# A change to a kernel

A Trainium2 kernel in raw Bass. Each change is traced through the code before it is run; then its result is given, and at the end why.

## The inputs

From the reference program:

~~~python
kernel_name = 'mk_dlrm_tower_d1_rec_r8_6da897'
~~~

The reference program's inputs, by name, type and shape:

~~~text
dense_ctx: float32 [2048, 16]
ids: int32 [2048, 39]
tbl_0: float32 [125000, 16]
tbl_1: float32 [125000, 16]
tbl_2: float32 [1250, 16]
tbl_3: float32 [125000, 16]
tbl_4: float32 [1000, 16]
tbl_5: float32 [1250, 16]
tbl_6: float32 [12500, 16]
tbl_7: float32 [1000, 16]
tbl_8: float32 [1000, 16]
tbl_9: float32 [125000, 16]
tbl_10: float32 [1250, 16]
tbl_11: float32 [1250, 16]
tbl_12: float32 [12500, 16]
tbl_13: float32 [1000, 16]
tbl_14: float32 [12500, 16]
tbl_15: float32 [1000, 16]
tbl_16: float32 [125000, 16]
tbl_17: float32 [125000, 16]
tbl_18: float32 [12500, 16]
tbl_19: float32 [12500, 16]
tbl_20: float32 [125000, 16]
tbl_21: float32 [1000, 16]
tbl_22: float32 [12500, 16]
tbl_23: float32 [12500, 16]
tbl_24: float32 [125000, 16]
tbl_25: float32 [12500, 16]
tbl_26: float32 [12500, 16]
tbl_27: float32 [12500, 16]
tbl_28: float32 [1250, 16]
tbl_29: float32 [12500, 16]
tbl_30: float32 [1000, 16]
tbl_31: float32 [1250, 16]
tbl_32: float32 [12500, 16]
tbl_33: float32 [1250, 16]
tbl_34: float32 [1000, 16]
tbl_35: float32 [12500, 16]
tbl_36: float32 [1000, 16]
tbl_37: float32 [1000, 16]
tbl_38: float32 [125000, 16]
W_top1: float32 [272, 512]
b_top1: float32 [512]
W_top2: float32 [512, 256]
b_top2: float32 [256]
W_top3: float32 [256, 1]
L0_rec_w0: float32 [39, 39, 128]
L0_rec_w1: float32 [39, 64, 128]
L0_rec_w2: float32 [39, 64, 128]
L0_rec_b0: float32 [128]
L0_rec_b1: float32 [128]
L0_rec_b2: float32 [128]
~~~

## The kernel

This version passes the check below.

~~~python
from contextlib import ExitStack
import concourse.bass as bass
from concourse import mybir
P = 128
B = 2048
F = 39
D = 16
S = 128
HALF = S // 2
BT = B // P
LANES = 4
Q = D // LANES
CHUNK = LANES * P
CHUNKS = BT * Q
ROT = 3
ROWS0 = ROT * F
ROTATIONS = list(range((F + 1) // 2))
T0 = -(-len(ROTATIONS) // ROT)
ROWS = F + ROT * T0
T1 = (F + 1) // 2
I0 = (T0 + 1) // 2
TILES0 = [tuple(range(2 * j, min(2 * j + 2, T0))) for j in range(I0)]
I1 = T1 // 2
PRODS = 8
HIS = 6
LOS = 4
SPREAD_PLACE = 5
TRANSPOSE_PLACE = 13
STACK_PLACE = 19
STORE_PAIR = 4
GATHER_PLACE = 2
SUM_PLACE = 8
EARLY = 25
LAG = 5
H1 = 512
H2 = 256
DENSE = 16
M1 = H1 // P
M2 = H2 // P
NB = 512
VOCAB = [125000, 125000, 1250, 125000, 1000, 1250, 12500, 1000, 1000, 125000, 1250, 1250, 12500, 1000, 12500,
         1000, 125000, 125000, 12500, 12500, 125000, 1000, 12500, 12500, 125000, 12500, 12500, 12500, 1250,
         12500, 1000, 1250, 12500, 1250, 1000, 12500, 1000, 1000, 125000]
ALU = mybir.AluOpType
ACT = mybir.ActivationFunctionType
F32 = mybir.dt.float32
I32 = mybir.dt.int32
F32R = mybir.dt.float32r
WHOLE, V, G = "whole", "V", "G"
KINDS1 = [WHOLE, G, WHOLE, V, V, G, WHOLE, G, V, G]
KINDS2 = [G, V, G, WHOLE, V, WHOLE, G, V, G, G]
HEAD2 = 7
LAYER1 = [(1, j, kind) for j, kind in enumerate(KINDS1)]
LAYER0 = [(0, j, WHOLE) for j in range(I0)]
LAYER2 = [(2, j, kind) for j, kind in enumerate(KINDS2)]
HEAD, TAIL = LAYER2[:HEAD2], LAYER2[HEAD2:]
MID = "T0T0T00"
MIDDLE = [(TAIL if x == "T" else LAYER0)[MID[:i].count(x)] for i, x in enumerate(MID)]
ITEMS = LAYER1 + MIDDLE + HEAD
FIRST_ITEMS = LAYER1 + LAYER0 + HEAD
LAST_ITEMS = LAYER1 + TAIL + HEAD + TAIL
TWICE = len(TAIL)
def count(items, kinds):
    return sum(kind in kinds for _, _, kind in items)
NI = len(ITEMS)
NS = count(ITEMS, (V, G))
WHOLE1, WHOLE2 = ([j for _, j, kind in layer if kind == WHOLE] for layer in (LAYER1, LAYER2))
SPLIT1, SPLIT2 = ([j for _, j, kind in layer if kind != WHOLE] for layer in (LAYER1, LAYER2))
ALL = (WHOLE, V, G)
assert Q % 2 == 0 and NI % PRODS == 0 and NS * Q % HIS == 0 and NS * Q % LOS == 0 and len(TAIL) == 3
def wait_past(eng, sem, value):
    if not isinstance(value, int) or value > 0:
        eng.wait_ge(sem, value)
def before(c, kinds=ALL):
    start = count(LAYER0, kinds)
    if isinstance(c, int) and c == 0:
        return start
    return start + count(FIRST_ITEMS, kinds) + count(ITEMS, kinds) * (c - 1)
def items_of(c):
    if isinstance(c, int):
        return LAYER0 if c < 0 else FIRST_ITEMS if c == 0 else LAST_ITEMS if c == CHUNKS - 1 else ITEMS
    return ITEMS
def upto(c, k, kinds=ALL):
    own = count(items_of(c)[:k + 1], kinds)
    return own if isinstance(c, int) and c < 0 else before(c, kinds) + own
def at(c, layer, j, late=False):
    where = [k for k, item in enumerate(items_of(c)) if item[:2] == (layer, j)]
    return where[-1 if late else 0]
def place(items, k):
    return k - len(TAIL) if items is FIRST_ITEMS else k
def back(c, k, n, kinds=ALL):
    while True:
        for i in range(k - 1, -1, -1):
            n -= items_of(c)[i][2] in kinds
            if n == 0:
                return c, i
        if isinstance(c, int) and c < 0:
            return None
        c, k = c - 1, len(items_of(c - 1))
def dlrm_tower(nc, tables, ids, dense_t, ident, w0a, w0b, w1_whole, w2_whole, w_split, cin_bias, wt1, bt1,
               wt2, bt2, wt3, x0rows, logits, out):
    with ExitStack() as ctx:
        def sb(name, shape, dt=F32):
            return ctx.enter_context(nc.sbuf_tensor(name, shape, dt))
        def ps(name, shape, dt=F32):
            return ctx.enter_context(nc.psum_tensor(name, shape, dt))
        def sem(name):
            return ctx.enter_context(nc.semaphore(name))
        ident_sb = sb("ident_sb", [P, P])
        w0_sb = sb("w0_sb", [P, T0, S])
        w1_sb = sb("w1_sb", [P, 2 * len(WHOLE1), S])
        w2_sb = sb("w2_sb", [P, 2 * len(WHOLE2), S])
        w_hi = sb("w_hi", [P, NS, 2, S], F32R)
        w_lo = sb("w_lo", [P, NS, 2, S], F32R)
        cb_sb = sb("cb_sb", [P, 3])
        wt3_sb = sb("wt3_sb", [P, M2])
        bt1_sb = sb("bt1_sb", [P, M1])
        bt2_sb = sb("bt2_sb", [P, M2])
        ids_sb = sb("ids_sb", [P, F], I32)
        emb = sb("emb", [P, F, D])
        emb_rot = sb("emb_rot", [P, D, ROWS0])
        x0stack = sb("x0stack", [ROWS0, CHUNK])
        x0rot = sb("x0rot", [P, T0, CHUNK])
        x0rep = sb("x0rep", [P, TWICE + I1, 2, CHUNK])
        prod = sb("prod", [P, PRODS, 2, CHUNK])
        hi = sb("hi", [P, HIS, 2, CHUNK], F32R)
        lo = sb("lo", [P, LOS, 2, CHUNK], F32R)
        direct = sb("direct", [P, 2, 2, CHUNK])
        lanesum = sb("lanesum", [P, 2, CHUNK // 2])
        logit = sb("logit", [P, 2, P])
        ps_h = ps("ps_h", [P, 2, CHUNK])
        maps1 = ps("maps1", [P, CHUNK])
        maps2 = ps("maps2", [P, CHUNK])
        ps_z0 = ps("ps_z0", [P, CHUNK])
        ps_z1 = ps("ps_z1", [P, CHUNK])
        ps_z2 = ps("ps_z2", [P, CHUNK])
        ps_x = ps("ps_x", [P, CHUNK])
        stage0 = prod[:, 0:2, :, :].rearrange("p a b n -> p (a b n)")[:, 0:2 * T0 * S] \
            .rearrange("p (a g m) -> p a g m", a=2, m=S)
        stage = x0rep[:, 0:5, :, :].rearrange("p a b n -> p (a b n)")[:, 0:NS * 2 * S] \
            .rearrange("p (k g m) -> p k g m", g=2, m=S)
        once = x0rep[:, I1 - TWICE:I1, :, :].rearrange("p a b n -> p (a b n)")
        dense_sb = once[0:DENSE, 0:B]
        wt1_sb = once[:, B:B + 2 * H1].rearrange("p (k m) -> p k m", k=2)
        wt2_sb = x0rot[:, 0:2, :].rearrange("p a n -> p (a n)").rearrange("p (k m) -> p k m", k=M1)
        wt1d_sb = x0rot[0:DENSE, 2, 0:H1]
        all_logits = x0rep[:, 3:I1 - TWICE, :, :].rearrange("p a b n -> p (a b n)") \
            .rearrange("p (k n) -> p k n", k=2)
        hidden = x0rep[:, 0:3, :, :].rearrange("p a b n -> p (a b) n")
        y_sb = direct[0:1, :, :, :].rearrange("p a b n -> p (a b n)")
        ps_h1 = (ps_h[:, 0, :], ps_h[:, 1, :], maps1[:, :], maps2[:, :])
        s_ids = sem("s_ids")
        s_cin_w = sem("s_cin_w")
        s_mlp_c = sem("s_mlp_c")
        s_mlp_w = sem("s_mlp_w")
        s_spill = sem("s_spill")
        s_reload = sem("s_reload")
        s_store = sem("s_store")
        s_rot = sem("s_rot")
        s_rep = [sem(f"s_rep{j}") for j in range(I1)]
        s_gather = sem("s_gather")
        s_w0 = sem("s_w0")
        s_whi = sem("s_whi")
        s_wlo = sem("s_wlo")
        s_spread = sem("s_spread")
        s_xt = sem("s_xt")
        s_stack = sem("s_stack")
        s_prod = sem("s_prod")
        s_hi = sem("s_hi")
        s_lov = sem("s_lov")
        s_log = sem("s_log")
        s_used = sem("s_used")
        s_maps1 = sem("s_maps1")
        s_maps2 = sem("s_maps2")
        s_direct0 = sem("s_direct0")
        s_direct1 = sem("s_direct1")
        s_direct2 = sem("s_direct2")
        s_add = sem("s_add")
        s_sum = sem("s_sum")
        s_h1 = sem("s_h1")
        s_h1r = sem("s_h1r")
        s_h2 = sem("s_h2")
        s_h2r = sem("s_h2r")
        s_y = sem("s_y")
        s_yc = sem("s_yc")
        s_out = sem("s_out")
        CIN_LOADS = 7
        ADDS = 2 * Q
        block = ctx.enter_context(nc.Block())
        def pair(parity, j):
            return x0rep[:, j + (TWICE if parity and j >= HEAD2 else 0), :, :]
        def wait_lo(eng, c, k):
            kind = items_of(c)[k][2]
            eng.wait_ge(s_lov if kind == V else s_log, upto(c, k, (kind,)))
        def wait_split_free(eng, c, k, buffers):
            past = back(c, k, buffers, (V, G))
            if past:
                eng.wait_ge(s_used, upto(*past))
        def prod_slot(c, k):
            if isinstance(c, int) and c < 0:
                return k
            return (before(0 if isinstance(c, int) and c == 0 else 1) + k) % PRODS
        def split_slot(q, c, k, buffers):
            own = count(items_of(c)[:k], (V, G))
            return (before(c if isinstance(c, int) and c == 0 else Q + q, (V, G)) + own) % buffers
        def make_lo(eng, op, c, q, k, done):
            eng.wait_ge(s_hi, upto(c, k, (V, G)))
            wait_split_free(eng, c, k, LOS)
            op(lo[:, split_slot(q, c, k, LOS), :, :], prod[:, prod_slot(c, k), :, :],
               hi[:, split_slot(q, c, k, HIS), :, :].bitcast(F32),
               ALU.subtract).then_inc(done, 1)
        @block.sync
        def _(sp):
            def store_rows(n, parity):
                sp.wait_ge(s_stack, n + 1)
                sp.nop(nofuse=True)
                if not isinstance(n, int) or n > 1:
                    sp.wait_ge(s_prod, upto(n - 2, I1 - 1))
                    sp.nop(nofuse=True)
                for at_row, rows in ((0, F), (F, ROWS - F)):
                    sp.dma_start(x0rows[parity, at_row:at_row + rows, :], x0stack[0:rows, :]).then_inc(s_store, 16)
            def rotations(n, parity):
                sp.wait_ge(s_store, 32 * (n + 1))
                sp.nop(nofuse=True)
                if not isinstance(n, int) or n > 0:
                    c = n - 2
                    sp.wait_ge(s_prod, upto(c, at(c, 0, I0 - 1)))
                    sp.nop(nofuse=True)
                for i in range(ROT):
                    rows = x0rows[parity, i:i + 1, :]
                    tiles = bass.AP(rows.tensor, rows.offset, [[CHUNK, F], [ROT * CHUNK, T0], [1, CHUNK]])
                    sp.dma_start(x0rot[F * i:F * (i + 1), :, :], tiles).then_inc(s_rot, 16)
            def replicate(n, parity, then=False):
                c = n - 1
                for j in list(range(HEAD2, I1)) + list(range(HEAD2)):
                    if then and j == STORE_PAIR:
                        store_rows(n + 1, 1 - parity)
                    if (not isinstance(n, int) or n > 0) and (2, j) in [x[:2] for x in items_of(c)]:
                        sp.wait_ge(s_prod, upto(c, at(c, 2, j)))
                        sp.nop(nofuse=True)
                    for i in range(2):
                        rows = x0rows[parity, 4 * j + i:4 * j + i + 3:2, :]
                        sp.dma_start(pair(parity, j)[HALF * i:HALF * (i + 1), :, :],
                                     rows[None, :, :].broadcast_to([HALF, 2, CHUNK])).then_inc(s_rep[j], 16)
                if then:
                    rotations(n + 1, 1 - parity)
            def spill(t):
                sp.wait_ge(s_add, ADDS * (t + 1))
                sp.nop(nofuse=True)
                sp.dma_start(logits[:, :, bass.ds(P * t, P)], logit[:, :, :]).then_inc(s_spill, 16)
            def load_ids(t):
                sp.wait_ge(s_gather, 16 * F * t)
                sp.nop(nofuse=True)
                sp.dma_start(ids_sb[:, :], ids[bass.ds(t, 1), :, :].rearrange("o p f -> (o p) f")) \
                    .then_inc(s_ids, 16)
            def step(t, q):
                c = Q * t + q
                replicate(c + 1, (q + 1) % 2, items_of(c + 1) is not LAST_ITEMS)
            sp.dma_start(ids_sb[:, :], ids[0]).then_inc(s_ids, 16)
            for dst, src in ((stage, w_split.rearrange("p (k g) m -> p k g m", g=2)),
                             (stage0[:, 0, :, :], w0a), (stage0[:, 1, :, :], w0b),
                             (ident_sb[:, :], ident), (w1_sb[:, :, :], w1_whole),
                             (w2_sb[:, :, :], w2_whole), (cb_sb[:, :], cin_bias)):
                sp.dma_start(dst, src).then_inc(s_cin_w, 16)
            for dst, src in ((wt3_sb[:, :], wt3), (bt1_sb[:, :], bt1), (bt2_sb[:, :], bt2)):
                sp.dma_start(dst, src).then_inc(s_mlp_c, 16)
            load_ids(1)
            sp.wait_ge(s_wlo, 1)
            store_rows(0, 0)
            rotations(0, 0)
            replicate(0, 0, then=True)
            step(0, 0)
            step(0, 1)
            with sp.Fori(0, BT - 2) as t:
                load_ids(t + 2)
                for q in range(2, Q):
                    step(t, q)
                step(t + 1, 0)
                spill(t)
                step(t + 1, 1)
            for q in range(2, Q):
                step(BT - 2, q)
            step(BT - 1, 0)
            spill(BT - 2)
            for q in range(1, Q - 1):
                step(BT - 1, q)
            end = CHUNKS - 1
            sp.wait_ge(s_prod, upto(end, at(end, 2, I1 - 1)))
            sp.dma_start(dense_sb, dense_t).then_inc(s_mlp_w, 16)
            sp.dma_start(wt1_sb, wt1[0:2 * P, :].rearrange("(k p) m -> p k m", p=P)).then_inc(s_mlp_w, 16)
            sp.dma_start(wt1d_sb, wt1[2 * P:, :]).then_inc(s_mlp_w, 16)
            sp.dma_start(wt2_sb, wt2.rearrange("(k p) m -> p k m", p=P)).then_inc(s_mlp_w, 16)
            sp.wait_ge(s_spill, 16 * (BT - 1))
            sp.wait_ge(s_prod, upto(end, at(end, 2, HEAD2 - 1)))
            sp.dma_start(all_logits[:, :, 0:P * (BT - 1)], logits[:, :, 0:P * (BT - 1)]).then_inc(s_reload, 16)
            sp.wait_ge(s_yc, B // NB)
            sp.dma_start(out.rearrange("b o -> o b"), y_sb).then_inc(s_out, 16)
            sp.wait_ge(s_out, 16)
        @block.gpsimd
        def _(pool):
            def gather(t, fields):
                for f in fields:
                    pool.indirect_dma_start(
                        emb[:, f, :], None, tables[f][:, :],
                        bass.IndirectOffsetOnAxis(ap=ids_sb[:, f:f + 1], axis=0)).then_inc(s_gather, 16)
            def lane_sums(t, q):
                c, half = Q * t + q, CHUNK // 2
                r = direct[:, q % 2, :, :]
                pool.wait_ge(s_direct0, c + 1)
                pool.wait_ge(s_direct1, c + 1)
                pool.wait_ge(s_direct2, c + 1)
                done = ADDS * t + (2 * q - 1 if q else 0)
                wait_past(pool, s_add, done)
                if q == 0:
                    pool.tensor_tensor(lanesum[:, :, :], r[:, :, 0:half], r[:, :, half:], ALU.add) \
                        .then_inc(s_add, 1)
                    pool.wait_ge(s_add, done + 1)
                else:
                    pool.tensor_tensor(lanesum[:, :, :], lanesum[:, :, :], r[:, :, 0:half], ALU.add) \
                        .then_inc(s_add, 1)
                    pool.wait_ge(s_add, done + 1)
                    pool.tensor_tensor(lanesum[:, :, :], lanesum[:, :, :], r[:, :, half:], ALU.add) \
                        .then_inc(s_add, 1)
                    pool.wait_ge(s_add, done + 2)
                pool.sem_inc(s_sum, 1)
                if q == Q - 1:
                    last = isinstance(t, int) and t == BT - 1
                    if last:
                        pool.wait_ge(s_prod, upto(c, at(c, 2, HEAD2 - 1)))
                    else:
                        wait_past(pool, s_spill, 16 * t)
                    pool.tensor_tensor(all_logits[:, :, P * t:] if last else logit[:, :, :],
                                       lanesum[:, :, 0:P], lanesum[:, :, P:half], ALU.add).then_inc(s_add, 1)
            def step(t, q, tile=None, fields=()):
                c = Q * t + q
                items = items_of(c)
                mine = [k for k, (_, _, kind) in enumerate(items) if kind == G]
                start, summed = GATHER_PLACE if q == 2 else 0, SUM_PLACE
                fields = list(fields)
                for n, k in enumerate(mine):
                    if n == summed and (not isinstance(c, int) or c > 0):
                        lane_sums(*((t, q - 1) if q else (t - 1, Q - 1)))
                    if n == start and fields and not (isinstance(c, int) and c < 2):
                        pool.wait_ge(s_ids, 16 * (tile + 1))
                        pool.nop(nofuse=True)
                        pool.wait_ge(s_spread, ROT * tile)
                        pool.nop(nofuse=True)
                    make_lo(pool, pool.tensor_tensor, c, q, k, s_log)
                    if n >= start and fields:
                        take = -(-len(fields) // (len(mine) - n))
                        gather(tile, fields[:take])
                        fields = fields[take:]
                assert not fields
            quarters = [range(F * i // 4, F * (i + 1) // 4) for i in range(4)]
            pool.wait_ge(s_ids, 16)
            gather(0, range(F))
            pool.wait_ge(s_ids, 32)
            pool.wait_ge(s_spread, ROT)
            gather(1, range(EARLY))
            step(0, 0, 1, range(EARLY, (EARLY + F) // 2))
            step(0, 1, 1, range((EARLY + F) // 2, F))
            with pool.Fori(0, BT - 2) as t:
                step(t, 2, t + 2, quarters[0])
                step(t, 3, t + 2, quarters[1])
                step(t + 1, 0, t + 2, quarters[2])
                step(t + 1, 1, t + 2, quarters[3])
            step(BT - 2, 2)
            step(BT - 2, 3)
            for q in range(Q - 1):
                step(BT - 1, q)
            step(BT - 1, Q - 1)
            lane_sums(BT - 1, Q - 1)
        @block.vector
        def _(dve):
            def wait_prod_free(c, k):
                past = back(c, k, PRODS)
                if past is None:
                    return
                if items_of(past[0])[past[1]][2] == WHOLE:
                    dve.wait_ge(s_used, upto(*past))
                else:
                    wait_lo(dve, *past)
            def twice(x):
                return x[:, None, :].broadcast_to([P, 2, CHUNK])
            def rotate(n, j, slot):
                if j == 0:
                    dve.wait_ge(s_stack, n + 1)
                    dve.wait_ge(s_rot, 16 * ROT * (n + 1))
                tiles = len(TILES0[j])
                nc.vector.tensor_tensor(prod[0:ROWS0, slot, 0:tiles, :],
                                        x0stack[:, None, :].broadcast_to([ROWS0, tiles, CHUNK]),
                                        x0rot[0:ROWS0, 2 * j:2 * j + tiles, :], ALU.mult).then_inc(s_prod, 1)
            def product(c, q, k):
                layer, j, _ = items_of(c)[k]
                slot = prod_slot(c, k)
                wait_prod_free(c, k)
                if layer == 0:
                    rotate(c + 1, j, slot)
                    return
                chunk, parity, maps, made = c, q % 2, maps1, s_maps1
                if layer == 2:
                    maps, made = maps2, s_maps2
                    if j >= HEAD2 and k < at(c, 2, 0):
                        chunk, parity = c - 1, (q + 1) % 2
                if j == 0:
                    dve.wait_ge(made, 2 * (c + 1))
                dve.wait_ge(s_rep[j], 32 * (chunk + 1))
                nc.vector.tensor_tensor(prod[:, slot, :, :], pair(parity, j), twice(maps), ALU.mult) \
                    .then_inc(s_prod, 1)
            def step(t, q, late):
                c = Q * t + q
                items = items_of(c)
                for k, (layer, j, kind) in enumerate(items):
                    waits = items is LAST_ITEMS and (layer, j) == (2, 0)
                    while late and (late[0][3] <= k or waits):
                        ago, q1, k1, _ = late.pop(0)
                        make_lo(dve, nc.vector.tensor_tensor, c - ago, q1, k1, s_lov)
                    product(c, q, k)
                    if kind == V:
                        late.append((0, q, k, k + LAG))
                return [(ago + 1, q1, k1, due - len(items)) for ago, q1, k1, due in late]
            dve.wait_ge(s_cin_w, 16 * CIN_LOADS)
            nc.vector.tensor_tensor(w0_sb[:, :, :], stage0[:, 0, :, :], stage0[:, 1, :, :], ALU.add) \
                .then_inc(s_w0, 1)
            dve.wait_ge(s_whi, 1)
            nc.vector.tensor_tensor(w_lo[:, :, :, :], stage, w_hi[:, :, :, :].bitcast(F32),
                                    ALU.subtract).then_inc(s_wlo, 1)
            dve.wait_ge(s_w0, 1)
            for j in range(I0):
                rotate(0, j, j)
            late = []
            for q in range(Q):
                late = step(0, q, late)
            with dve.Fori(1, BT - 1) as t:
                for q in range(Q):
                    late = step(t, q, late)
            for q in range(Q):
                late = step(BT - 1, q, late)
            for _, q, k, _ in late:
                make_lo(dve, nc.vector.tensor_tensor, CHUNKS - 1, q, k, s_lov)
        @block.scalar
        def _(act):
            def spread(t):
                act.wait_ge(s_gather, 16 * F * (t + 1))
                wait_past(act, s_xt, Q * t)
                for i in range(ROT):
                    nc.scalar.activation(emb_rot[:, :, F * i:F * (i + 1)].rearrange("p d f -> p f d"),
                                         emb[:, :, :], ACT.Copy).then_inc(s_spread, 1)
            def stack_copy(n, made):
                act.wait_ge(s_xt, n + 1)
                wait_past(act, s_prod, made)
                wait_past(act, s_store, 32 * n)
                nc.scalar.activation(x0stack[:, :], ps_x[0:ROWS0, :], ACT.Copy).then_inc(s_stack, 1)
            def relu_maps(z, layer, rows, maps, contracted, done):
                act.wait_ge(s_used, contracted)
                for at in (0, HALF):
                    nc.scalar.activation(maps[at:at + HALF, :], z[rows:rows + HALF, :], ACT.Relu,
                                         bias=cb_sb[rows:rows + HALF, layer:layer + 1]).then_inc(done, 1)
            def relu_direct(z, layer, rows, parity, done):
                nc.scalar.activation(direct[rows:rows + HALF, parity, 0, :], z[rows:rows + HALF, :], ACT.Relu,
                                     bias=cb_sb[rows:rows + HALF, layer:layer + 1]).then_inc(done, 1)
            def relu2(c, parity, contracted):
                act.wait_ge(s_used, contracted)
                nc.scalar.activation(direct[:, parity, 1, :], ps_z2[:, :], ACT.Relu,
                                     bias=cb_sb[:, 2:3]).then_inc(s_direct2, 1)
            def round_hi(c, q, k):
                act.wait_ge(s_prod, upto(c, k))
                wait_split_free(act, c, k, HIS)
                nc.scalar.activation(hi[:, split_slot(q, c, k, HIS), :, :], prod[:, prod_slot(c, k), :, :],
                                     ACT.Copy).then_inc(s_hi, 1)
            def step(t, q):
                c = Q * t + q
                items = items_of(c)
                more, first = items is not LAST_ITEMS, items is FIRST_ITEMS
                ahead = more and items_of(c + 1) is not LAST_ITEMS
                head = at(c, 2, 0)
                for k, (layer, j, kind) in enumerate(items):
                    if k == head:
                        if not first:
                            act.wait_ge(s_prod, upto(c, at(c, 2, I1 - 1)))
                        relu_maps(ps_z1, 1, HALF, maps2, upto(c, I1 - 1), s_maps2)
                    if kind != WHOLE:
                        round_hi(c, q, k)
                    if k == SPREAD_PLACE and q == 2 and ahead:
                        spread(t + 1)
                    if k == place(items, STACK_PLACE) and ahead:
                        stack_copy(c + 2, upto(c, at(c, 0, I0 - 1)))
                    if k == head + 0:
                        relu_direct(ps_z1, 1, 0, q % 2, s_direct1)
                    if k == head + 5 and not first:
                        relu2(c - 1, (q + 1) % 2, upto(c, at(c, 2, I1 - 1)))
                    if k == head + 5 and more:
                        relu_maps(ps_z0, 0, 0, maps1, upto(c, at(c, 0, I0 - 1)), s_maps1)
                    if k == head + 6 and more:
                        wait_past(act, s_sum, c)
                        relu_direct(ps_z0, 0, HALF, (q + 1) % 2, s_direct0)
            act.wait_ge(s_cin_w, 16 * CIN_LOADS)
            nc.scalar.activation(w_hi[:, :, :, :], stage, ACT.Copy).then_inc(s_whi, 1)
            spread(0)
            stack_copy(0, 0)
            relu_maps(ps_z0, 0, 0, maps1, I0, s_maps1)
            relu_direct(ps_z0, 0, HALF, 0, s_direct0)
            stack_copy(1, I0)
            for q in range(Q):
                step(0, q)
            with act.Fori(1, BT - 1) as t:
                for q in range(Q):
                    step(t, q)
            for q in range(Q):
                step(BT - 1, q)
            end = CHUNKS - 1
            relu2(end, end % 2, upto(end, len(LAST_ITEMS) - 1))
            act.wait_ge(s_mlp_c, 16 * 3)
            def mlp(n):
                for m in range(M1):
                    act.wait_ge(s_h1, M1 * n + m + 1)
                    if m == 0:
                        wait_past(act, s_h2, M2 * n)
                    nc.scalar.activation(hidden[:, m, :], ps_h1[m], ACT.Relu,
                                         bias=bt1_sb[:, m:m + 1]).then_inc(s_h1r, 1)
                for m, z in enumerate((ps_z0, ps_z1)):
                    act.wait_ge(s_h2, M2 * n + m + 1)
                    if m == 0:
                        wait_past(act, s_y, n)
                    nc.scalar.activation(hidden[:, M1 + m, :], z[:, :], ACT.Relu,
                                         bias=bt2_sb[:, m:m + 1]).then_inc(s_h2r, 1)
                act.wait_ge(s_y, n + 1)
                nc.scalar.activation(y_sb[0:1, bass.ds(NB * n, NB)], ps_z2[0:1, :], ACT.Copy).then_inc(s_yc, 1)
            mlp(0)
            with act.Fori(1, B // NB) as n:
                mlp(n)
        @block.tensor
        def _(pe):
            def transposes(n, q):
                wait_past(pe, s_stack, n)
                for d in range(LANES):
                    last = nc.tensor.transpose(ps_x[0:ROWS0, P * d:P * (d + 1)],
                                               emb_rot[:, LANES * q + d, :], ident_sb[:, :])
                last.then_inc(s_xt, 1)
            def whole(item, slot, w, tiles, z, first, final, rows=P):
                pe.wait_ge(s_prod, item)
                for i, tile in enumerate(tiles):
                    last = nc.tensor.matmul(z[:, :], w[0:rows, tile, :], prod[0:rows, slot, i, :],
                                            start=first and i == 0, stop=final and i == len(tiles) - 1)
                last.then_inc(s_used, 1)
            def contract(c, q, k):
                layer, j, kind = items_of(c)[k]
                slot = prod_slot(c, k)
                z = (ps_z0, ps_z1, ps_z2)[layer]
                if j == 0:
                    wait_past(pe, (s_direct0, s_direct1, s_direct2)[layer], c + 1 if layer == 0 else c)
                if layer == 0:
                    whole(upto(c, k), slot, w0_sb, TILES0[j], z, j == 0, j == I0 - 1, ROWS0)
                    return
                if kind == WHOLE:
                    w, wholes = (w1_sb, WHOLE1) if layer == 1 else (w2_sb, WHOLE2)
                    tile = 2 * wholes.index(j)
                    whole(upto(c, k), slot, w, (tile, tile + 1), z, j == 0, j == I1 - 1)
                    return
                hi_slot, lo_slot = split_slot(q, c, k, HIS), split_slot(q, c, k, LOS)
                row = SPLIT1.index(j) if layer == 1 else len(SPLIT1) + SPLIT2.index(j)
                pe.wait_ge(s_hi, upto(c, k, (V, G)))
                for i in range(2):
                    for w in (w_lo, w_hi):
                        nc.tensor.matmul(z[:, :], w[:, row, i, :], hi[:, hi_slot, i, :],
                                         start=j == 0 and i == 0 and w is w_lo, stop=False)
                wait_lo(pe, c, k)
                for i in range(2):
                    last = nc.tensor.matmul(z[:, :], w_hi[:, row, i, :], lo[:, lo_slot, i, :],
                                            start=False, stop=j == I1 - 1 and i == 1)
                last.then_inc(s_used, 1)
            def step(t, q):
                c = Q * t + q
                items = items_of(c)
                ahead = items is not LAST_ITEMS and items_of(c + 1) is not LAST_ITEMS
                for k in range(len(items)):
                    if k == place(items, TRANSPOSE_PLACE) and ahead:
                        if q == Q - 2:
                            pe.wait_ge(s_spread, ROT * (t + 2))
                        transposes(c + 2, (q + 2) % Q)
                    contract(c, q, k)
            pe.wait_ge(s_cin_w, 16 * CIN_LOADS)
            pe.wait_ge(s_spread, ROT)
            for q in range(2):
                transposes(q, q)
            pe.wait_ge(s_w0, 1)
            for k in range(I0):
                contract(-1, 0, k)
            pe.wait_ge(s_wlo, 1)
            for q in range(Q):
                step(0, q)
            with pe.Fori(1, BT - 1) as t:
                for q in range(Q):
                    step(t, q)
            for q in range(Q):
                step(BT - 1, q)
            pe.wait_ge(s_mlp_c, 16 * 3)
            pe.wait_ge(s_mlp_w, 16 * 4)
            pe.wait_ge(s_reload, 16)
            pe.wait_ge(s_add, ADDS * BT)
            pe.wait_ge(s_direct2, CHUNKS)
            def mlp(n):
                cols = bass.ds(NB * n, NB)
                wait_past(pe, s_h1r, M1 * n)
                for m in range(M1):
                    ms = slice(P * m, P * (m + 1))
                    for k in range(2):
                        nc.tensor.matmul(ps_h1[m], wt1_sb[:, k, ms], all_logits[:, k, cols], start=k == 0, stop=False)
                    nc.tensor.matmul(ps_h1[m], wt1d_sb[:, ms], dense_sb[:, cols], start=False, stop=True) \
                        .then_inc(s_h1, 1)
                wait_past(pe, s_h2r, M2 * n)
                for m, z in enumerate((ps_z0, ps_z1)):
                    for k in range(M1):
                        pe.wait_ge(s_h1r, M1 * n + k + 1)
                        last = nc.tensor.matmul(z[:, :], wt2_sb[:, k, P * m:P * (m + 1)], hidden[:, k, :],
                                                start=k == 0, stop=k == M1 - 1)
                    last.then_inc(s_h2, 1)
                wait_past(pe, s_yc, n)
                for k in range(M2):
                    pe.wait_ge(s_h2r, M2 * n + k + 1)
                    last = nc.tensor.matmul(ps_z2[0:1, :], wt3_sb[:, k:k + 1], hidden[:, M1 + k, :],
                                            start=k == 0, stop=k == M2 - 1)
                last.then_inc(s_y, 1)
            mlp(0)
            with pe.Fori(1, B // NB) as n:
                mlp(n)
def kernel(**inputs):
    import numpy as np
    import concourse.bacc as bacc
    from concourse.bass_utils import run_bass_kernel_spmd as run
    f32 = np.float32
    x = {k: np.asarray(v) for k, v in inputs.items()}
    w0 = x["L0_rec_w0"]
    w0a, w0b = np.zeros((P, T0, S), f32), np.zeros((P, T0, S), f32)
    h = np.arange(F)
    for n, r in enumerate(ROTATIONS):
        t, i = divmod(n, ROT)
        k = (h + r) % F
        w0a[i * F + h, t] = w0[h, k]
        if r:
            w0b[i * F + h, t] = w0[k, h]
    def pairs(w):
        full = np.zeros((2 * T1, HALF, S), f32)
        full[:F] = w
        return np.ascontiguousarray(full.reshape(T1, P, S).transpose(1, 0, 2))
    swap = np.r_[HALF:S, 0:HALF]
    w1, w2 = pairs(x["L0_rec_w1"][:, :, swap]), pairs(x["L0_rec_w2"])
    def tiles(w, items):
        return np.ascontiguousarray(w[:, [2 * j + i for j in items for i in range(2)]])
    cin_bias = np.stack([x["L0_rec_b0"], x["L0_rec_b1"][swap], x["L0_rec_b2"]], axis=1)
    wt1 = x["W_top1"][np.r_[swap, S:S + S + DENSE]]
    arrays = {
        "ids": np.ascontiguousarray(x["ids"].reshape(BT, P, F)),
        "dense_t": np.ascontiguousarray(x["dense_ctx"].T),
        "ident": np.eye(P, dtype=f32),
        "w0a": w0a,
        "w0b": w0b,
        "w1_whole": tiles(w1, WHOLE1),
        "w2_whole": tiles(w2, WHOLE2),
        "w_split": np.concatenate([tiles(w1, SPLIT1), tiles(w2, SPLIT2)], axis=1),
        "cin_bias": np.ascontiguousarray(cin_bias),
        "wt1": np.ascontiguousarray(wt1),
        "bt1": np.ascontiguousarray(x["b_top1"].reshape(M1, P).T),
        "wt2": x["W_top2"],
        "bt2": np.ascontiguousarray(x["b_top2"].reshape(M2, P).T),
        "wt3": np.ascontiguousarray(x["W_top3"].reshape(M2, P).T),
    }
    tables = {f"tbl_{f}": x[f"tbl_{f}"] for f in range(F)}
    nc = bacc.Bacc("TRN2", target_bir_lowering=False, num_devices=1)
    def dram(name, a):
        return nc.dram_tensor(name, a.shape, mybir.dt.from_np(a.dtype), kind="ExternalInput").ap()
    tbl_aps = [dram(f"tbl_{f}", tables[f"tbl_{f}"]) for f in range(F)]
    aps = {name: dram(name, a) for name, a in arrays.items()}
    out = nc.dram_tensor("out", (B, 1), F32, kind="ExternalOutput").ap()
    x0rows = nc.dram_tensor("x0rows", (2, ROWS, CHUNK), F32, kind="Internal").ap()
    logits = nc.dram_tensor("logits", (P, 2, P * (BT - 1)), F32, kind="Internal").ap()
    dlrm_tower(nc, tbl_aps, x0rows=x0rows, logits=logits, out=out, **aps)
    arrays.update(tables)
    r = run(nc, [arrays], core_ids=[0])
    return r.results[0]["out"]
~~~

## The check

Each version is built for the chip and then run in the instruction-level simulator with its race detector on. The run must end, and the outputs must be finite and agree with the reference within bounds. A version can fail by a data race, a semaphore race, a deadlock, NaN or inf, wrong values, a read of memory that it has not written, or a refusal by the build. The simulator fills memory that was never written with NaN and refuses most reads of bytes that still belong to an earlier tile.

## Change 1, to the kernel above

~~~diff
--- before.py
+++ after.py
@@ -156,6 +156,7 @@
         s_spill = sem("s_spill")
         s_reload = sem("s_reload")
         s_store = sem("s_store")
+        s_rot_start = sem("s_rot_start")
         s_rot = sem("s_rot")
         s_rep = [sem(f"s_rep{j}") for j in range(I1)]
         s_gather = sem("s_gather")
@@ -226,10 +227,12 @@
                     c = n - 2
                     sp.wait_ge(s_prod, upto(c, at(c, 0, I0 - 1)))
                     sp.nop(nofuse=True)
-                for i in range(ROT):
-                    rows = x0rows[parity, i:i + 1, :]
-                    tiles = bass.AP(rows.tensor, rows.offset, [[CHUNK, F], [ROT * CHUNK, T0], [1, CHUNK]])
-                    sp.dma_start(x0rot[F * i:F * (i + 1), :, :], tiles).then_inc(s_rot, 16)
+                start = isinstance(n, int) and n == 0
+                for first, tiles, landed in ((0, 2, s_rot_start), (2, T0 - 2, s_rot)) if start else ((0, T0, s_rot),):
+                    for i in range(ROT):
+                        rows = x0rows[parity, ROT * first + i:ROT * first + i + 1, :]
+                        rows = bass.AP(rows.tensor, rows.offset, [[CHUNK, F], [ROT * CHUNK, tiles], [1, CHUNK]])
+                        sp.dma_start(x0rot[F * i:F * (i + 1), first:first + tiles, :], rows).then_inc(landed, 16)
             def replicate(n, parity, then=False):
                 c = n - 1
                 for j in list(range(HEAD2, I1)) + list(range(HEAD2)):
@@ -385,6 +388,10 @@
             def rotate(n, j, slot):
                 if j == 0:
                     dve.wait_ge(s_stack, n + 1)
+                start = isinstance(n, int) and n == 0
+                if start and j == 0:
+                    dve.wait_ge(s_rot_start, 16 * ROT)
+                if j == (1 if start else 0):
                     dve.wait_ge(s_rot, 16 * ROT * (n + 1))
                 tiles = len(TILES0[j])
                 nc.vector.tensor_tensor(prod[0:ROWS0, slot, 0:tiles, :],
@@ -525,6 +532,8 @@
                     nc.scalar.activation(hidden[:, M1 + m, :], z[:, :], ACT.Relu,
                                          bias=bt2_sb[:, m:m + 1]).then_inc(s_h2r, 1)
                 act.wait_ge(s_y, n + 1)
+                if isinstance(n, int) and n == 0:
+                    act.wait_ge(s_sum, CHUNKS)
                 nc.scalar.activation(y_sb[0:1, bass.ds(NB * n, NB)], ps_z2[0:1, :], ACT.Copy).then_inc(s_yc, 1)
             mlp(0)
             with act.Fori(1, B // NB) as n:
@@ -597,8 +606,8 @@
             pe.wait_ge(s_mlp_c, 16 * 3)
             pe.wait_ge(s_mlp_w, 16 * 4)
             pe.wait_ge(s_reload, 16)
-            pe.wait_ge(s_add, ADDS * BT)
-            pe.wait_ge(s_direct2, CHUNKS)
+            pe.wait_ge(s_direct0, CHUNKS)
+            pe.wait_ge(s_direct1, CHUNKS)
             def mlp(n):
                 cols = bass.ds(NB * n, NB)
                 wait_past(pe, s_h1r, M1 * n)
@@ -616,14 +625,18 @@
                                                 start=k == 0, stop=k == M1 - 1)
                     last.then_inc(s_h2, 1)
                 wait_past(pe, s_yc, n)
+                if isinstance(n, int) and n == 0:
+                    pe.wait_ge(s_direct2, CHUNKS)
                 for k in range(M2):
                     pe.wait_ge(s_h2r, M2 * n + k + 1)
                     last = nc.tensor.matmul(ps_z2[0:1, :], wt3_sb[:, k:k + 1], hidden[:, M1 + k, :],
                                             start=k == 0, stop=k == M2 - 1)
                 last.then_inc(s_y, 1)
             mlp(0)
-            with pe.Fori(1, B // NB) as n:
+            with pe.Fori(1, B // NB - 1) as n:
                 mlp(n)
+            pe.wait_ge(s_add, ADDS * BT)
+            mlp(B // NB - 1)
 def kernel(**inputs):
     import numpy as np
     import concourse.bacc as bacc
~~~

### Trace

1. The hunks in order.
   - (a) A new semaphore `s_rot_start`.
   - (b) `rotations`: for n == 0, two groups of three DMAs into `x0rot`, tiles 0..1 on `s_rot_start` and the rest on `s_rot`; other n keep one group.
   - (c) `rotate`: for n == 0, j == 0 waits on `s_rot_start` and j == 1 on `s_rot`.
   - (d) ACT `mlp(0)` waits `s_sum` >= `CHUNKS` before writing `y_sb`, which aliases `direct`.
   - (e) PE before the MLP: the waits on `s_add` and `s_direct2` go; waits on `s_direct0` and `s_direct1` come.
   - (f) PE `mlp(0)` waits `s_direct2` before `ps_z2`; the loop covers n = 1, 2; then the `s_add` wait and `mlp(3)`.

2. Constants: `ROTATIONS` has 20 entries, T0 = 7, ROWS = 39 + 21 = 60, ROWS0 = 117, I0 = 4, TILES0 = (0,1),(2,3),(4,5),(6). I1 = 10, CHUNKS = 64, ADDS = 8, BT = 16. Semaphores number fewer than 70 with the new one, against the 256 on the core, of which some are reserved.

3. Hunk (b), indices. Group one reads row i + h + 3t for t = 0, 1. Group two starts at row 6 + i with 5 tiles, so its highest row is 6 + 2 + 38 + 12 = 58 < 60. Destinations are `x0rot[.., 0:2]` and `x0rot[.., 2:7]`; partitions 0..116 are filled by i = 0..2. Tile t of group two receives offset 3(2 + t) + i, exactly what the old AP gave that tile. The conditional in the `for` header yields a tuple of triples either way.

4. Do the counts of `s_rot` still match? At n = 0 group two gives 3 × 16 = 48, equal to 16·ROT·1. `rotations(1,1)` adds 48, reaching 96 = 16·ROT·2. The total is unchanged.

5. Could `s_rot` >= 48 be met by increments of `rotations(1,1)`? Its DMAs follow `wait_ge(s_prod, upto(-1, 3))` = 4. The fourth `s_prod` comes from `rotate(0,3)`, after `rotate(0,1)` has passed its wait. The same wait keeps the new contents of `x0rot` behind all four readers. `s_rot_start` receives exactly 48, and the wait asks for all 48, as the DMA page of the Trainium skill requires for landed data.

6. Hunk (c), reads. `rotate(0,0)` reads tiles 0..1, covered by `s_rot_start`. j = 1, 2, 3 read tiles 2..6 after `s_rot` >= 48 on the same in-order DVE queue. Group two may still be writing tiles 2..6 while tiles 0..1 are read, on disjoint bytes. Inside `step`, `rotate(c + 1, ...)` has n >= 1 or an expression, so its wait remains at j == 0. `s_stack` is unchanged.

7. Hunk (e): what did the removed `s_add` >= 128 order? It meant the last lane sums, hence all of `s_direct0..2`, and the last logits block. The buffers the MLP overwrites or reads are taken in turn.
   - `ps_h`: used by nothing before the MLP.
   - `maps1`, `maps2`: written by `mlp(0)` as `ps_h1[2]`, `ps_h1[3]`. Are DVE's product reads finished? The last item of chunk 63 is (2, 9, G). PE's `wait_ge(s_hi, ...)` for it depends on ACT's `wait_ge(s_prod, upto(c, k))`, which counts every product. The ACT writes of the maps precede those products through `s_maps1` and `s_maps2`. No reader is left.
   - `ps_z0`: last read by `relu_direct` into `direct`. `s_direct0` gets 1 before the steps and 1 in each of 63 steps with `more`, so 64 is reached. `relu_maps` reads of it are ordered through `s_maps1`, DVE and the contractions.
   - `ps_z1`: `s_direct1` gets one per step, 64. Its `relu_maps` reads are ordered through `s_maps2`.

8. `ps_z2`: ACT's `relu2(end)` may still be running when PE starts `mlp(0)`. The first write of `ps_z2` in the MLP follows `pe.wait_ge(s_direct2, CHUNKS)`: 63 increments from steps c = 1..63 plus one from `relu2(end)` make 64. Before that, PE writes only `ps_h`, the maps, `ps_z0` and `ps_z1`, other banks than `ps_z2`, so no bank is shared with that ACT read.

9. Logit data. `all_logits` is `x0rep[:, 3:7]`, 2 × 2048 columns. The reload brings columns 0..1919 under `s_reload`; Pool writes 1920..2047 at the last sum. `mlp(0)` reads 0..511, n = 1 reads 512..1023, n = 2 reads 1024..1535, all reloaded. `mlp(3)` reads 1536..2047 after `s_add` >= 128. Per tile `s_add` gains 1 + 2·3 + 1 = 8, so 128 is exactly the last write. Could Pool's late write hit a byte PE reads in n = 0..2? For each k the column ranges are disjoint.

10. `hidden` is `x0rep[:, 0:3]`; ACT writes it after `s_h1`. PE has passed `s_reload`, and the reload followed `s_prod` through chunk 63's HEAD, which read pairs 0..2. Chunk 63 has parity 1, so its final TAIL products read pairs 10..12, away from the weights in 7..9. Pool does not touch 0..2.

11. Hunk (d): `y_sb` flattens `direct[0:1]`; n = 0, 1 land in parity 0 and n = 2, 3 in parity 1. Pool's sums for chunks 62 and 63 read both parities. Without `s_add` at PE's start, does anything order ACT's `y_sb` write after those reads? `act.wait_ge(s_sum, CHUNKS)` in `mlp(0)`: `pool.sem_inc(s_sum, 1)` comes after a wait on `s_add` that covers the reads, once per chunk, 64 in all. The final Pool add reads only `lanesum`. Later n follow on ACT's own queue.

12. Can the new waits form a cycle? Pool's `lane_sums(15, 3)` needs `s_direct0..2` = 64, all incremented before ACT enters `mlp(0)`, and its split halves need no MLP work. PE's `s_direct0`/`s_direct1` waits also need only pre-MLP ACT work. PE's late `s_add` needs Pool's last add, which waits on chunk 63's HEAD products and no MLP. ACT at n = 3 simply waits for `s_h1` of `mlp(3)`.

13. Loop bounds: PE runs n = 0, {1, 2}, 3; ACT runs 0, {1, 2, 3}. In `mlp(3)` the waits become 12, 6 and 3 and the slice `bass.ds(1536, 512)`, matching ACT's expressions at n = 3. The `n == 0` guards are false there.

14. Every moved wait has a replacement ahead of the access it guarded. The riskiest new access is ACT's `y_sb` write over `direct` while Pool may be summing chunk 63; `act.wait_ge(s_sum, CHUNKS)` closes it. The early read of `x0rot` tiles 0..1 is closed by `s_rot_start` at 48. The forecast is a pass.

Verdict before the run: it passes the check (chance of passing: 93 in 100).

### Result

The version passed the check.

## Why change 1 passed

A near version failed with a semaphore race:

~~~text
SemaphoreRace: DVE (I-1878) waits for semaphore $107 s_rot >= 48, which can be met by SP (I-73) (incremented it to 16), SP (I-74) (incremented it to 32), SP (I-75) (incremented it to 48) and also by SP (I-76) (incremented it to 64), SP (I-77) (incremented it to 80), SP (I-78) (incremented it to 96): on hardware the wait may pass after either.
~~~

From that version to this one:

~~~diff
--- before.py
+++ after.py
@@ -157,4 +157,5 @@
         s_reload = sem("s_reload")
         s_store = sem("s_store")
+        s_rot_start = sem("s_rot_start")
         s_rot = sem("s_rot")
         s_rep = [sem(f"s_rep{j}") for j in range(I1)]
@@ -227,9 +228,10 @@
                     sp.wait_ge(s_prod, upto(c, at(c, 0, I0 - 1)))
                     sp.nop(nofuse=True)
-                for first, tiles in ((0, 2), (2, T0 - 2)) if isinstance(n, int) and n == 0 else ((0, T0),):
+                start = isinstance(n, int) and n == 0
+                for first, tiles, landed in ((0, 2, s_rot_start), (2, T0 - 2, s_rot)) if start else ((0, T0, s_rot),):
                     for i in range(ROT):
                         rows = x0rows[parity, ROT * first + i:ROT * first + i + 1, :]
                         rows = bass.AP(rows.tensor, rows.offset, [[CHUNK, F], [ROT * CHUNK, tiles], [1, CHUNK]])
-                        sp.dma_start(x0rot[F * i:F * (i + 1), first:first + tiles, :], rows).then_inc(s_rot, 16)
+                        sp.dma_start(x0rot[F * i:F * (i + 1), first:first + tiles, :], rows).then_inc(landed, 16)
             def replicate(n, parity, then=False):
                 c = n - 1
@@ -387,9 +389,9 @@
                 if j == 0:
                     dve.wait_ge(s_stack, n + 1)
-                if not isinstance(n, int) or n > 0:
-                    if j == 0:
-                        dve.wait_ge(s_rot, 16 * ROT * (n + 2))
-                elif j < 2:
-                    dve.wait_ge(s_rot, 16 * ROT * (j + 1))
+                start = isinstance(n, int) and n == 0
+                if start and j == 0:
+                    dve.wait_ge(s_rot_start, 16 * ROT)
+                if j == (1 if start else 0):
+                    dve.wait_ge(s_rot, 16 * ROT * (n + 1))
                 tiles = len(TILES0[j])
                 nc.vector.tensor_tensor(prod[0:ROWS0, slot, 0:tiles, :],
~~~

The first rotation load is cut into two groups of three DMAs, and `rotate(0, 0)` may start once tiles 0 and 1 have landed. The place that could most easily break is the wait for that first group.

In the near version both groups incremented `s_rot`. DVE waited for `s_rot >= 48`, and the message names six SP increments, I-73 to I-75 reaching 48 and I-76 to I-78 reaching 96, all in flight together. The second three could help fill the first count, so the wait did not show that tiles 0 and 1 had landed.

Here `then_inc(landed, 16)` sends the first group to `s_rot_start`, which gets 3 × 16 = 48 in all, and `dve.wait_ge(s_rot_start, 16 * ROT)` asks for all 48. The second group takes `s_rot` to 48, and `j == 1` waits for that. The next increments of `s_rot` come from `rotations(1, 1)`, which SP issues only after `s_prod` reaches 4, hence after `rotate(0, 3)` and after DVE has passed that wait.

The rule comes from the message, and the DMA page of the Trainium skill states the same for two DMAs in flight on one semaphore.

On a chip. No chip run of this version is shown, and a pass in the simulator leaves that open.

The trace in hindsight. Step 5 decided it: it gives `s_rot_start` exactly 48 with a wait for all 48, and orders the second use of `s_rot` behind `s_prod` >= 4. Steps 7 to 11 recount correctly: 64 increments each on `s_direct0`, `s_direct1` and `s_direct2`, 64 on `s_sum`, and 8 × 16 = 128 on `s_add`. In step 8, 63 plus one is right for `s_direct2`. The pass settles, for the simulator, the doubts on `s_rot` counts, the `y_sb` alias of `direct`, and the late `s_add` wait.

To carry over. When one DMA load is split so that a reader can start on its first part, check that the parts in flight together increment different semaphores, and that a semaphore's next batch is ordered after the earlier wait on it or after the increments which that wait counted.
